# A change to a kernel

A Trainium2 kernel in raw Bass. Each change is traced through the code before it is run; then its result is given, and at the end why.

## The reference

~~~python
import numpy as np
import jax
import jax.numpy as jnp
def _softmax(x, axis=-1):
    return jax.nn.softmax(x, axis=axis)
def _gelu(x):
    return jax.nn.gelu(x, approximate=True)
def _silu(x):
    return jax.nn.silu(x)
def _sigmoid(x):
    return jax.nn.sigmoid(x)
def _layernorm(x, axis=-1, eps=1e-05):
    m = jnp.mean(x, axis=axis, keepdims=True)
    v = jnp.var(x, axis=axis, keepdims=True)
    return (x - m) / jnp.sqrt(v + eps)
def _scatter_add(tgt, idx, src, axis=0):
    return tgt.at[idx].add(src)
def _segment_sum(src, seg, n):
    return jax.ops.segment_sum(src, seg, n)
kernel_name = 'mk_xattn_seq_d1_seqx_r2_40f633'
def setup_inputs(seed: int=0):
    np.random.seed(seed)
    _w = jnp.asarray
    def _rec_inputs():
        import jax
        import jax.numpy as jnp
        _rk = jax.random.key(seed)
        x = -0.000719 + 1.001 * jax.random.normal(jax.random.fold_in(_rk, 1), (2, 2048, 640), jnp.float32)
        _lenS = 2048 - jax.random.randint(jax.random.fold_in(_rk, 7), (2,), 0, max(1, 2048 // 4) + 1, jnp.int32)
        _lenS2 = 154 - jax.random.randint(jax.random.fold_in(_rk, 8), (2,), 0, max(1, 154 // 4) + 1, jnp.int32)
        _ctx_2048P = jax.random.normal(jax.random.fold_in(_rk, 11), (2, 16, 1024), jnp.float32)
        _ctx_2048c = jax.random.dirichlet(jax.random.fold_in(_rk, 511), 0.3 * jnp.ones((16,), jnp.float32), (2, 154))
        _ctx_2048t = jnp.einsum('bsk,bkd->bsd', _ctx_2048c, _ctx_2048P)
        _ctx_2048t = _ctx_2048t * jax.lax.rsqrt(jnp.mean(jnp.square(_ctx_2048t)) + 1e-12) * 0.953939
        ctx_2048 = 0.00257118 + 0.99863 * (_ctx_2048t + 0.3 * jax.random.normal(jax.random.fold_in(_rk, 611), (2, 154, 1024), jnp.float32))
        fside_S_0 = jax.random.uniform(jax.random.fold_in(_rk, 12), (2048,), jnp.float32, 0.0, 0.999706)
        return (x, ctx_2048, fside_S_0)
    x, ctx_2048, fside_S_0 = _rec_inputs()
    def _L0_xattn_setup():
        import jax, jax.numpy as jnp
        import numpy as np
        HEADS = 20
        NUM_TOKENS = 4
        IP_SCALE = 1.0
        SEM_SCALE = 0.5
        RESCALE = 1.0
        EPS = 1e-12
        def _l2norm(x, axis=-1):
            n = jnp.sqrt(jnp.sum(x * x, axis=axis, keepdims=True))
            return x / jnp.maximum(n, EPS)
        key = jax.random.key(seed)
        ks = jax.random.split(key, 10)
        B, S, C = (2, 512, 640)
        T, E = (81, 1024)
        inp = {'hidden_states': jax.random.normal(ks[0], (B, S, C), jnp.float32), 'encoder_hidden_states': jax.random.normal(ks[1], (B, T, E), jnp.float32), 'spatial_mask': jax.random.uniform(ks[2], (S,), jnp.float32), 'W_q': jax.random.normal(ks[3], (C, C), jnp.float32) * C ** (-0.5), 'W_k': jax.random.normal(ks[4], (E, C), jnp.float32) * E ** (-0.5), 'W_v': jax.random.normal(ks[5], (E, C), jnp.float32) * E ** (-0.5), 'W_k_ip': jax.random.normal(ks[6], (E, C), jnp.float32) * E ** (-0.5), 'W_v_ip': jax.random.normal(ks[7], (E, C), jnp.float32) * E ** (-0.5), 'W_out': jax.random.normal(ks[8], (C, C), jnp.float32) * C ** (-0.5), 'b_out': jnp.zeros((C,), jnp.float32)}
        return inp
    _L0_xattn_all = _L0_xattn_setup()
    _L0_xattn_in = {k: v for k, v in _L0_xattn_all.items() if k in ('W_q', 'W_k', 'W_v', 'W_k_ip', 'W_v_ip', 'W_out', 'b_out')}
    del _L0_xattn_all
    return {'x': x, 'ctx_2048': ctx_2048, 'fside_S_0': fside_S_0, 'L0_xattn_W_q': _L0_xattn_in['W_q'], 'L0_xattn_W_k': _L0_xattn_in['W_k'], 'L0_xattn_W_v': _L0_xattn_in['W_v'], 'L0_xattn_W_k_ip': _L0_xattn_in['W_k_ip'], 'L0_xattn_W_v_ip': _L0_xattn_in['W_v_ip'], 'L0_xattn_W_out': _L0_xattn_in['W_out'], 'L0_xattn_b_out': _L0_xattn_in['b_out']}
def reference(x, ctx_2048, fside_S_0, L0_xattn_W_q, L0_xattn_W_k, L0_xattn_W_v, L0_xattn_W_k_ip, L0_xattn_W_v_ip, L0_xattn_W_out, L0_xattn_b_out):
    import jax
    import jax.numpy as jnp
    def _L0_xattn_ref(hidden_states, encoder_hidden_states, spatial_mask, W_q, W_k, W_v, W_k_ip, W_v_ip, W_out, b_out):
        import jax, jax.numpy as jnp
        import numpy as np
        HEADS = 20
        NUM_TOKENS = 4
        IP_SCALE = 1.0
        SEM_SCALE = 0.5
        RESCALE = 1.0
        EPS = 1e-12
        def _l2norm(x, axis=-1):
            n = jnp.sqrt(jnp.sum(x * x, axis=axis, keepdims=True))
            return x / jnp.maximum(n, EPS)
        B, S, C = hidden_states.shape
        H = HEADS
        Dh = C // H
        attn_scale = Dh ** (-0.5)
        residual = hidden_states
        text_ehs = encoder_hidden_states[:, :-NUM_TOKENS]
        ip_ehs = encoder_hidden_states[:, -NUM_TOKENS:]
        def heads(x):
            return x.reshape(B, -1, H, Dh).transpose(0, 2, 1, 3)
        q = heads(hidden_states @ W_q)
        k_t = heads(text_ehs @ W_k)
        v_t = heads(text_ehs @ W_v)
        scores_t = jnp.einsum('bhsd,bhtd->bhst', q, k_t) * attn_scale
        probs_t = jax.nn.softmax(scores_t, axis=-1)
        text_out = jnp.einsum('bhst,bhtd->bhsd', probs_t, v_t)
        text_out = text_out.transpose(0, 2, 1, 3).reshape(B, S, C)
        k_ip = heads(ip_ehs @ W_k_ip)
        v_ip = heads(ip_ehs @ W_v_ip)
        attn_scores = jnp.einsum('bhsd,bhnd->bhsn', q, k_ip) * attn_scale
        qsem = jnp.einsum('bhst,bte->bhse', probs_t, text_ehs)
        qsem = _l2norm(qsem)
        ip_n = _l2norm(ip_ehs)
        sem = jnp.einsum('bhse,bne->bhsn', qsem, ip_n)
        sem = jax.lax.stop_gradient(sem)
        fused = attn_scores + SEM_SCALE * sem
        probs_ip = jax.nn.softmax(fused, axis=-1)
        probs_ip = probs_ip * spatial_mask[None, None, :, None]
        ip_out = jnp.einsum('bhsn,bhnd->bhsd', probs_ip, v_ip)
        ip_out = ip_out.transpose(0, 2, 1, 3).reshape(B, S, C)
        out = text_out + IP_SCALE * ip_out
        out = out @ W_out + b_out
        out = out + residual
        return out / RESCALE
    x = _L0_xattn_ref(x, ctx_2048, fside_S_0, L0_xattn_W_q, L0_xattn_W_k, L0_xattn_W_v, L0_xattn_W_k_ip, L0_xattn_W_v_ip, L0_xattn_W_out, L0_xattn_b_out)
    return x
_drawn_inputs = setup_inputs
def setup_inputs(seed=0):
    import zlib
    import numpy as np
    out = dict(_drawn_inputs(seed))
    spreads = {'L0_xattn_b_out': (0.0, 0.1)}
    factors = {}
    for name, (base, spread) in spreads.items():
        noise = np.random.default_rng([zlib.crc32(name.encode()), seed]).standard_normal(out[name].shape)
        drawn = base * np.exp(spread * noise) if base else spread * noise
        out[name] = jnp.asarray(drawn.astype(out[name].dtype))
    for name, factor in factors.items():
        out[name] = (out[name] * factor).astype(out[name].dtype)
    return out
~~~

## The kernel

This version passes the check below. Parts that the changes do not touch are left out, as marked.

~~~python
from contextlib import ExitStack
import concourse.bass as bass
from concourse import mybir
F32 = mybir.dt.float32
F16 = mybir.dt.float16
ACT = mybir.ActivationFunctionType
ALU = mybir.AluOpType
AX_X = mybir.AxisListType.X
P = 128
HEADS = 20
NIP = 4
EPS = 1e-12
SEM_SCALE = 0.5
BANK_B, BANK_T, BANK_N, BANK_M = 0, 2, 4, 6
def repeated(ap, axis, n):
    shape = list(ap.shape)
    shape[axis] = n
    return ap.broadcast_to(shape)
def xattn_program(nc, x, ctx, mask, w_q, w_k, w_v, w_k_ip, w_v_ip, w_out, b_out, out):
    B, S, C = x.shape
    TA, E = ctx.shape[1:]
    T = TA - NIP
    TR = T - P
    D = C // HEADS
    SCALE = float(D) ** -0.5
    CC = C // P
    EC = E // P
    HG = P // D
    NG = HEADS // HG
    NPR = HEADS // 2
    TPB = S // P
    NT = B * TPB
    HALF = C // 2
    NHN = HEADS * NIP
    W = D + NIP + 1 + T
    W_A, W_Z, W_G = D, D + NIP, D + NIP + 1
    WR = W_G + TR
    HI, LO = 0, 1
    assert D == 32 and NG == CC == 5 and 0 < TR <= D and TA * 2 <= 512 and W * 2 <= 512
    C_REST = B * P
    C_IP = C_REST + B * 32
    C_IPN = C_IP + B * NIP
    C_ALL = C_IPN + B * NIP
    x_t = x.rearrange("b (t p) c -> (b t) p c", p=P)
    out_t = out.rearrange("b (t p) c -> (b t) p c", p=P)
    with ExitStack() as stack:
        def sb(name, shape, dt=F32):
            return stack.enter_context(nc.sbuf_tensor(name, shape, dt))
        def sem(name):
            return stack.enter_context(nc.semaphore(name))
        ps = stack.enter_context(nc.psum_tensor("ps", [P, 8, 512], F32))
# ... lines 52 to 68 left out
        AREA = 29200
        area = sb("area", [P, AREA])
        cut = [0]
        def part(rows, *dims, dt=F32):
            n = 1
            for d in dims:
                n *= d
            words = n if dt == F32 else (n + 1) // 2
            view = area[0:rows, cut[0]:cut[0] + words]
            cut[0] += words
            assert cut[0] <= AREA
            if dt != F32:
                view = view.bitcast(dt)
            if len(dims) == 1:
                return view
            names = "abcd"[:len(dims)]
            return view.rearrange(f"p ({' '.join(names)}) -> p {' '.join(names)}",
                                  **dict(zip(names[1:], dims[1:])))
# ... lines 87 to 94 left out
        mask_rows = part(TPB, P)
        vip_blk = part(P, B, CC * (NHN // CC + NHN))
        w_stage = part(P, 2, EC, C)
        wq_sb = part(P, CC, C)
        wo_sb = part(P, CC, C)
        k_nat = part(P, 2, B, NG, TA, dt=F16)
        g_nat = part(P, 2, B, W - D + 1, dt=F16)
# ... lines 102 to 108 left out
        rT = part(P, 2, 2, P, dt=F16)
        stats = part(P, 2, HEADS, W_G)
        text = part(P, HEADS, D)
        oT = part(P, 2, CC + 1, P, dt=F16)
        x_res = part(P, 2, C)
        y = part(P, 2, C)
        x_hat = part(P, C)
        x_junk = part(P, C)
        xT = part(P, 2, CC, P, dt=F16)
        q_hl = part(P, 2, CC * P, dt=F16)
        q_stack = part(P, 2, HG, NG * P, dt=F16)
        x_sq = part(P, 2)
        x_sqg = part(P, 2)
        x_rn = part(P, 2)
        row_n = part(P, 2)
        row_c = part(P, 2)
        s_max = part(P, 2, HG)
        s_bias = part(P, 2, HG)
        ege = part(P, 2, HEADS)
        ip_score = part(P, 2, HEADS, NIP)
        z_inv = part(P, HEADS)
        z_rho = part(P, HEADS)
        z_sq = part(P, HEADS)
        n_sq = part(P, HEADS)
        n_inv = part(P, HEADS)
        sem_raw = part(P, HEADS, NIP)
        fused = part(P, HEADS, NIP)
        f_max = part(P, HEADS)
        f_diff = part(P, HEADS, NIP)
        e_ip = part(P, HEADS, NIP)
        ip_sum = part(P, HEADS)
        ip_inv = part(P, HEADS)
        ip_w = part(P, HEADS)
        p_ip = part(P, P)
        (R_CTX, R_WK, R_WKI, R_WV, R_WVI, R_WQ, R_WO, KF, KIF, VF, AF, GF, G2F, WQF, WOF, C1, C2,
         RHO, WVF, YM, GSC, R_WVJ, SCR0, SCR1, SCR2, N_WVJ) = range(26)
        (N_CTX, N_WK, N_WKI, N_WV, N_WVI, N_WQ, N_WO, M0) = range(8)
        def F(k):
            return fac[:, k:k + 1]
        def N(k):
            return mx[:, k:k + 1]
        ld_ctx, ld_ip, ld_k, ld_v, ld_kip, ld_vip, ld_q, ld_out, ld_small = (
            sem(f"ld_{n}") for n in ("ctx", "ip", "k", "v", "kip", "vip", "q", "out", "small"))
        ident_ready, zeroed, half_ready, ident_zero, ip_sq_ready, ip_guard, ip_rn_ready, ip_nrm_ready = (
            sem(n) for n in ("ident_ready", "zeroed", "half_ready", "ident_zero", "ip_sq_ready",
                             "ip_guard", "ip_rn_ready", "ip_nrm_ready"))
        part_max, all_max, fac_link, fac_ready = (
            sem(n) for n in ("part_max", "all_max", "fac_link", "fac_ready"))
        job_done, job_act, job_dve = sem("job_done"), sem("job_act"), sem("job_dve")
        wsplit_hi, wsplit_lo, k_stacked, tables_ready = (
            sem(n) for n in ("wsplit_hi", "wsplit_lo", "k_stacked", "tables_ready"))
        ld_x = [sem("ld_x0"), sem("ld_x1")]
        ld_qs = [sem("ld_qs0"), sem("ld_qs1")]
        ld_res = [sem("ld_res0"), sem("ld_res1")]
        st_y = [sem("st_y0"), sem("st_y1")]
        xsq_ready, xsq_guard, xrn_ready, xhat_ready, rown_ready, rowc_ready = (
            sem(n) for n in ("xsq_ready", "xsq_guard", "xrn_ready", "xhat_ready", "rown_ready", "rowc_ready"))
        xT_psum, xT_hi, xT_lo, q_psum, q_hi, q_lo = (
            sem(n) for n in ("xT_psum", "xT_hi", "xT_lo", "q_psum", "q_hi", "q_lo"))
        scores, max_ready, bias_ready, e_ready, rest_scaled, rest_hi, rest_lo = (
            sem(n) for n in ("scores", "max_ready", "bias_ready", "e_ready", "rest_scaled", "rest_hi",
                             "rest_lo"))
        eT_psum, rT_psum, eT_hi, eT_lo, rT_ready, prod, stats_ready, dots = (
            sem(n) for n in ("eT_psum", "rT_psum", "eT_hi", "eT_lo", "rT_ready", "prod", "stats_ready", "dots"))
        z_link, z_ready, text_ready, nsq_ready, ninv_ready, chain = (
            sem(n) for n in ("z_link", "z_ready", "text_ready", "nsq_ready", "ninv_ready", "chain"))
        diff_ready, eip_ready, ipw_ready, pip_ready, pip_zero = (
            sem(n) for n in ("diff_ready", "eip_ready", "ipw_ready", "pip_ready", "pip_zero"))
        oT_psum, oT_hi, oT_lo, y_psum, y_ready, res_ready = (
            sem(n) for n in ("oT_psum", "oT_hi", "oT_lo", "y_psum", "y_ready", "res_ready"))
        block = stack.enter_context(nc.Block())
        jobs = [("ctxT", c, 0, "act" if c % 2 else "dve") for c in range(EC)]
        jobs += [("kT", g, 0, "both") for g in range(NG)]
        jobs += [("v", b, h, "both") for b in range(B) for h in range(2)]
        jobs += [("v_rest", h, 0, "both") for h in range(2)]
        jobs += [("kip", 0, 0, "both")]
        jobs += [("g", b, 0, "both") for b in range(B)] + [("g_rest", 0, 0, "both")]
        jobs += [("mask", 0, 0, "act"), ("vip", 0, 0, "act")]
        jobs += [("wv", b, h, "both") for b in range(B) for h in range(2)]
        def job_at(kind):
            return [k for k, j in enumerate(jobs) if j[0] == kind]
        def by_act(k):
            return sum(j[3] in ("act", "both") for j in jobs[:k + 1])
        def by_dve(k):
            return sum(j[3] in ("dve", "both") for j in jobs[:k + 1])
        def emptied(eng, k):
            if jobs[k][3] == "act":
                eng.wait_ge(job_act, by_act(k))
            else:
                eng.wait_ge(job_dve, by_dve(k))
        def prepared(eng):
            eng.wait_ge(job_done, len(jobs))
            eng.wait_ge(job_act, by_act(len(jobs) - 1))
            eng.wait_ge(job_dve, by_dve(len(jobs) - 1))
            eng.wait_ge(wsplit_lo, 2)
            eng.wait_ge(tables_ready, 1)
            eng.wait_ge(k_stacked, 16 * 4 * HG)
        NP, PPB = NT // 2, TPB // 2
        SEGMENTS = []
# ... lines 208 to 210 left out
        def tiles(eng):
            for lo, hi, b in SEGMENTS:
                if hi - lo == 1:
                    for u in range(2):
                        yield lo * 2 + u, u, b, lo == b * PPB
                else:
                    with eng.Fori(lo, hi) as pair:
                        for u in range(2):
                            yield pair * 2 + u, u, b, False
        def known(n):
            return isinstance(n, int)
        def before(n, k):
            return known(n) and n < k
        def loads_ahead(n):
            return not known(n) or n + 2 < NT
        @block.sync
        def _(sp):
# ... lines 228 to 238 left out
            def load_x(n, u):
                sp.dma_start(x_in[:, u, :], x_t[n]).then_inc(ld_x[u], 16)
# ... lines 241 to 254 left out
            def stack_queries(n, u):
                if not before(n, 2):
                    sp.wait_ge(scores, (n - 1) * NG)
                sp.wait_ge(q_hi, n + 1)
                sp.wait_ge(q_lo, n + 1)
                for hl in range(2):
                    for j in range(HG):
                        for k in (2 * hl, 2 * hl + 1):
                            sp.dma_start(q_stack[32 * k:32 * k + 32, u, j, :],
                                         q_hl[32 * j:32 * j + 32, hl, :]).then_inc(ld_qs[u], 16)
# ... lines 265 to 267 left out
            for n, u, _b, _f in tiles(sp):
# ... lines 269 to 277 left out
                if not before(n, 2):
                    sp.wait_ge(y_ready, n - 1)
                    sp.dma_start(out_t[n - 2], y[:, u, :]).then_inc(st_y[u], 16)
            sp.wait_ge(y_ready, NT - 2)
            sp.dma_start(x_res[:, 1, :], x_t[NT - 1]).then_inc(ld_res[1], 16)
            for n in (NT - 2, NT - 1):
                sp.wait_ge(y_ready, n + 1)
                sp.dma_start(out_t[n], y[:, n % 2, :]).then_inc(st_y[n % 2], 16)
            for k in range(2):
                sp.wait_ge(st_y[k], 16 * NT // 2)
        @block.gpsimd
        def _(pool):
# ... lines 290 to 303 left out
            def across(k, m):
                pool.wait_ge(part_max, k + 1)
                nc.gpsimd.partition_all_reduce(N(m), N(M0 + m), P, bass.bass_isa.ReduceOp.max
                                               ).then_inc(all_max, 1)
# ... lines 308 to 336 left out
            def norm_inverse(n):
                pool.wait_ge(nsq_ready, n + 1)
                nc.gpsimd.tensor_tensor(n_inv, n_sq, minus_half[:], ALU.pow).then_inc(ninv_ready, 1)
            def text_part(n, u):
                pool.wait_ge(z_ready, n + 1)
                if not before(n, 1):
                    pool.wait_ge(oT_psum, n)
                nc.gpsimd.tensor_tensor(text, stats[:, u, :, 0:D],
                                        repeated(z_rho.rearrange("p (h a) -> p h a", a=1), 2, D), ALU.mult
                                        ).then_inc(text_ready, 1)
            def residual(n, u):
                pool.wait_ge(ld_res[u], (n - u + 2) * 8)
                nc.gpsimd.tensor_tensor(x_res[:, u, :], x_res[:, u, :], bias_sb[:], ALU.add
                                        ).then_inc(res_ready, 1)
            def split_rest(i, g):
# ... lines 352 to 355 left out
                if not (known(i) and i < 1):
                    pool.wait_ge(rT_psum, i)
                nc.gpsimd.tensor_tensor(rest_up, src, up, ALU.mult).then_inc(rest_scaled, 1)
                nc.gpsimd.tensor_tensor(e_rest[:, :, HI], src, up, ALU.mult).then_inc(rest_hi, 1)
                pool.wait_ge(rest_scaled, i + 1)
                pool.wait_ge(rest_hi, i + 1)
# ... lines 362 to 382 left out
            def both(dst, src, k, rows=slice(0, P)):
                f = fac[rows, k:k + 1]
                if high:
                    return high(dst(HI), src, f)
                return low(dst(LO), src, f, dst(HI))
# ... lines 388 to 432 left out
        FACTORS = {"kT": 1, "v": 2, "v_rest": 2, "kip": 5, "g": 1, "g_rest": 1, "wv": 6}
        X_UP, Q_DOWN, P_UP = 2.0 ** 10, 2.0 ** -8, 2.0 ** 14
        @block.scalar
        def _(act):
            def copy(o, i, scale=1.0):
                return nc.scalar.activation(o, i, ACT.Copy, scale=scale)
            def split_weight(done, loaded, dst, src, factors, f):
                act.wait_ge(loaded, 16)
                act.wait_ge(fac_ready, factors)
                copy(dst, src, F(f)).then_inc(wsplit_hi, 1)
# ... lines 443 to 456 left out
            def row_squares(n, u):
                act.wait_ge(ld_x[u], (n - u + 2) * 8)
                if not before(n, 1):
                    act.wait_ge(xsq_guard, n)
                nc.scalar.activation(x_junk, x_in[:, u, :], ACT.Square, accum_out=x_sq[:, u:u + 1]
                                     ).then_inc(xsq_ready, 1)
            def x_high(n):
                act.wait_ge(xT_psum, n + 1)
                if not before(n, 1):
                    act.wait_ge(q_psum, n)
                copy(xT[:, HI], ps_m[:, 0:C].rearrange("p (c s) -> p c s", c=CC), X_UP
                     ).then_inc(xT_hi, 1)
            def q_high(n, u):
                act.wait_ge(q_psum, n + 1)
                if not before(n, 1):
                    act.wait_ge(ld_qs[1 - u], (n + u) * 128)
                copy(q_hl[:, HI, :], ps_m[:, 0:C], Q_DOWN).then_inc(q_hi, 1)
            def e_high(i, par):
                act.wait_ge(eT_psum, i + 1)
                if not (known(i) and i < 2):
                    act.wait_ge(prod, i - 1)
                copy(eT[:, par, HI, :], ps[:, BANK_T, :], P_UP).then_inc(eT_hi, 1)
            def copy_rest(i, par):
                act.wait_ge(rT_psum, i + 1)
                copy(rT[:, par].rearrange("p a s -> p (a s)"),
                     ps[:, BANK_T + 1, 0:P].bitcast(F16)).then_inc(rT_ready, 1)
            def copy_stats(i, g, u):
                act.wait_ge(dots, i + 1)
                src = ps[:, BANK_N:BANK_N + 2, 0:2 * W].rearrange("p b (h w) -> p b h w", h=2)
                dst = stats[:, u, g * HG:(g + 1) * HG, :].rearrange("p (b h) w -> p b h w", b=2)
                copy(dst, src[:, :, :, 0:W_G]).then_inc(stats_ready, 1)
            def exps(i, par, g, u):
                act.wait_ge(bias_ready, i + 1)
                if not (known(i) and i < NG):
                    act.wait_ge(dots, i - NG + 1)
                for j in range(HG):
                    src = ps[:, BANK_B + j // 2, (j % 2) * TA:(j % 2) * TA + T]
                    last = nc.scalar.activation(e[:, g, j, :], src, ACT.Exp, bias=s_bias[:, par, j:j + 1],
                                                scale=row_c[:, u:u + 1])
                last.then_inc(e_ready, 1)
            def exp_ip(n):
                act.wait_ge(diff_ready, n + 1)
                nc.scalar.activation(e_ip, f_diff, ACT.Exp).then_inc(eip_ready, 1)
            def out_high(n):
                act.wait_ge(oT_psum, n + 1)
                if not before(n, 1):
                    act.wait_ge(y_psum, 2 * n)
                copy(oT[:, HI], ps_m[:, 0:C + P].rearrange("p (c s) -> p c s", c=CC + 1)
                     ).then_inc(oT_hi, 1)
            for n in range(2):
                row_squares(n, n)
            for n in range(2):
                x_high(n)
                q_high(n, n)
            exps(0, 0, 0, 0)
            for n, u, _b, _f in tiles(act):
                for g in range(NG):
                    i = n * NG + g
                    par = (u * NG + g) % 2
                    if g == 4 and not before(n, 1):
                        exp_ip(n - 1)
                    e_high(i, par)
                    if g == 0 and not before(n, 2):
                        out_high(n - 2)
                    if not (known(i) and i == NT * NG - 1):
                        exps(i + 1, 1 - par, (g + 1) % NG, u if g < NG - 1 else 1 - u)
                    if g == 4 and loads_ahead(n):
                        q_high(n + 2, u)
                    copy_rest(i, par)
                    if g == 2 and loads_ahead(n):
                        x_high(n + 2)
                    if not (known(i) and i < 1):
                        copy_stats(i - 1, (g - 1) % NG, u if g >= 1 else 1 - u)
                    if g == 0 and loads_ahead(n):
                        row_squares(n + 2, u)
            copy_stats(NT * NG - 1, NG - 1, 1)
            out_high(NT - 2)
            exp_ip(NT - 1)
            out_high(NT - 1)
        @block.vector
        def _(dve):
            def ts(o, i, s1, s2=None, op0=ALU.mult, op1=None):
                if s2 is None:
                    return nc.vector.tensor_scalar(o, i, s1, None, op0)
                return nc.vector.tensor_scalar(o, i, s1, s2, op0, op1 or ALU.mult)
            def low_part(o, i, f, high):
                return nc.vector.scalar_tensor_tensor(out=o, in0=i, scalar=f, in1=high, op0=ALU.mult,
                                                      op1=ALU.subtract)
            links = [0]
            def link(ins):
                links[0] += 1
                ins.then_inc(fac_link, 1)
                dve.wait_ge(fac_link, links[0])
            def largest(dst, src):
                return nc.vector.tensor_reduce(dst, src, axis=AX_X, op=ALU.max, apply_absolute_value=True)
            def magnitude(m, k, src, r):
                if src is not None:
                    flat = src.rearrange("p a n -> p (a n)")
                    largest(N(M0 + m), flat).then_inc(part_max, 1)
                dve.wait_ge(all_max, k + 1)
                link(ts(N(m), N(m), 1e-15, op0=ALU.max))
                link(nc.vector.reciprocal(F(r), N(m)))
            dve.wait_ge(ld_ip, 16 * B)
            nc.vector.tensor_tensor_reduce(out=ip_nrm, in0=ip_raw, in1=ip_raw, scale=1.0,
                                           scalar=0.0, op0=ALU.mult, op1=ALU.add,
                                           accum_out=ip_sq).then_inc(ip_sq_ready, 1)
            dve.wait_ge(ip_sq_ready, 1)
            ts(ip_sqg, ip_sq, EPS * EPS, op0=ALU.max).then_inc(ip_guard, 1)
            link(nc.vector.memset(fac[:, SCR0:SCR2 + 1], 0.0))
            dve.wait_ge(ld_ctx, 32 * B)
            link(largest(fac[0:P, SCR0:SCR0 + 1], ctx_main.rearrange("p a n -> p (a n)")))
# ... lines 568 to 622 left out
            for k in range(len(jobs)):
# ... lines 624 to 626 left out
                if kind == "mask":
                    dve.wait_ge(job_dve, by_dve(k))
                    dve.wait_ge(zeroed, 6)
                    for hl in range(2):
                        for b in range(B):
                            src = g_nat[:, hl, b:b + 1, 0:W - D]
                            nc.vector.tensor_copy(t_main[:, hl, b, :, D:W], repeated(src, 1, HEADS))
                            for q in range(4):
                                rows, r = slice(32 * q, 32 * q + TR), slice(32 * b, 32 * b + TR)
                                vr = v_rest[r, hl, :].rearrange("p (n h d) -> p n h d", h=2, d=D)
                                nc.vector.tensor_copy(t_rest[rows, hl, b, :, q % 2, 0:D], vr[:, :, q % 2, :])
                                last = nc.vector.tensor_copy(
                                    t_rest[rows, hl, b, :, q % 2, D:WR],
                                    repeated(g_rest[r, hl:hl + 1, 0:WR - D], 1, NPR))
# ... lines 641 to 644 left out
                if who == "both":
                    dve.wait_ge(job_act, by_act(k))
                    dve.wait_ge(fac_ready, FACTORS[kind])
                empty(k, None, low_part, nc.vector.tensor_copy
                      ).then_inc(job_dve, 1)
            prepared(dve)
            def row_factors(n, u):
                dve.wait_ge(xrn_ready, n + 1)
                if not before(n, 2):
                    dve.wait_ge(e_ready, (n - 1) * NG)
                nc.vector.reciprocal(row_n[:, u:u + 1], x_rn[:, u:u + 1]).then_inc(rown_ready, 1)
                dve.wait_ge(rown_ready, n + 1)
                ts(row_c[:, u:u + 1], row_n[:, u:u + 1], F(C1)).then_inc(rowc_ready, 1)
            def x_low(n):
                dve.wait_ge(xT_hi, n + 1)
                low_part(xT[:, LO], ps_m[:, 0:C].rearrange("p (c s) -> p c s", c=CC), X_UP, xT[:, HI]
                         ).then_inc(xT_lo, 1)
            def q_low(n):
                dve.wait_ge(q_hi, n + 1)
                low_part(q_hl[:, LO, :], ps_m[:, 0:C], Q_DOWN, q_hl[:, HI, :]).then_inc(q_lo, 1)
            def maxima(i, par, g, u):
                dve.wait_ge(scores, i + 1)
                src = ps[:, BANK_B:BANK_B + 2, 0:2 * TA].rearrange("p b (h t) -> p b h t", h=2)
                nc.vector.tensor_reduce(s_max[:, par, :].rearrange("p (b h) -> p b h", b=2),
                                        src[:, :, :, 0:T], axis=AX_X, op=ALU.max).then_inc(max_ready, 1)
                ts(ip_score[:, u, g * HG:(g + 1) * HG, :].rearrange("p (b h) n -> p b h n", b=2),
                   src[:, :, :, T:TA], row_n[:, u:u + 1], F(C2))
                dve.wait_ge(max_ready, i + 1)
                ts(s_bias[:, par, :], s_max[:, par, :], row_c[:, u:u + 1], -1.0).then_inc(bias_ready, 1)
            def e_low(i, par):
                dve.wait_ge(eT_hi, i + 1)
                low_part(eT[:, par, LO, :], ps[:, BANK_T, :], P_UP, eT[:, par, HI, :]).then_inc(eT_lo, 1)
            def group_dots(i, g, u):
                dve.wait_ge(prod, i + 1)
                for j in range(HG):
                    lo = (j % 2) * W + W_G
                    last = nc.vector.tensor_tensor_reduce(
                        out=e[:, g, j, :], in0=ps[:, BANK_N + j // 2, lo:lo + T], in1=e[:, g, j, :],
                        scale=1.0, scalar=0.0, op0=ALU.mult, op1=ALU.add,
                        accum_out=ege[:, u, g * HG + j:g * HG + j + 1])
                last.then_inc(dots, 1)
            CH = 6
            def tail_a(n, u):
                z = stats[:, u, :, W_Z]
                dve.wait_ge(stats_ready, (n + 1) * NG)
                if not before(n, 1):
                    dve.wait_ge(text_ready, n)
                nc.vector.tensor_tensor(z_sq, z, z, ALU.mult).then_inc(chain, 1)
                nc.vector.reciprocal(z_inv, z).then_inc(z_link, 1)
                dve.wait_ge(chain, n * CH + 1)
                dve.wait_ge(dots, (n + 1) * NG)
                nc.vector.scalar_tensor_tensor(out=n_sq, in0=z_sq, scalar=F(GSC), in1=ege[:, u, :],
                                               op0=ALU.mult, op1=ALU.max).then_inc(nsq_ready, 1)
                dve.wait_ge(z_link, n + 1)
                ts(z_rho, z_inv, F(RHO)).then_inc(z_ready, 1)
            def tail_b(n, u):
                dve.wait_ge(ninv_ready, n + 1)
                nc.vector.tensor_tensor(sem_raw, stats[:, u, :, W_A:W_Z],
                                        repeated(n_inv.rearrange("p (h a) -> p h a", a=1), 2, NIP), ALU.mult
                                        ).then_inc(chain, 1)
                dve.wait_ge(chain, n * CH + 2)
                nc.vector.scalar_tensor_tensor(out=fused, in0=sem_raw, scalar=SEM_SCALE * 2.0 ** -14,
                                               in1=ip_score[:, u], op0=ALU.mult, op1=ALU.add
                                               ).then_inc(chain, 1)
                dve.wait_ge(chain, n * CH + 3)
                nc.vector.tensor_reduce(f_max, fused, axis=AX_X, op=ALU.max).then_inc(chain, 1)
                dve.wait_ge(chain, n * CH + 4)
                nc.vector.tensor_tensor(f_diff, fused, repeated(f_max.rearrange("p (h a) -> p h a", a=1), 2, NIP),
                                        ALU.subtract).then_inc(diff_ready, 1)
            def tail_c(n, col):
                dve.wait_ge(eip_ready, n + 1)
                nc.vector.reduce_sum(ip_sum, e_ip, AX_X).then_inc(chain, 1)
                dve.wait_ge(chain, n * CH + 5)
                nc.vector.reciprocal(ip_inv, ip_sum).then_inc(chain, 1)
                dve.wait_ge(chain, n * CH + 6)
                ts(ip_w, ip_inv, mask_sb[:, col], P_UP).then_inc(ipw_ready, 1)
                dve.wait_ge(ipw_ready, n + 1)
                if not before(n, 1):
                    dve.wait_ge(oT_psum, n)
                nc.vector.tensor_tensor(
                    p_ip[:, 0:NHN].rearrange("p (h n) -> p h n", n=NIP), e_ip,
                    repeated(ip_w.rearrange("p (h a) -> p h a", a=1), 2, NIP), ALU.mult
                ).then_inc(pip_ready, 1)
            def out_low(n):
                dve.wait_ge(oT_hi, n + 1)
                nc.vector.tensor_tensor(oT[:, LO], ps_m[:, 0:C + P].rearrange("p (c s) -> p c s", c=CC + 1),
                                        oT[:, HI], ALU.subtract).then_inc(oT_lo, 1)
            def add_residual(n, u):
                dve.wait_ge(y_psum, 2 * (n + 1))
                dve.wait_ge(res_ready, n + 1)
                if not before(n, 2):
                    dve.wait_ge(st_y[u], (n - u) * 8)
                nc.vector.scalar_tensor_tensor(
                    out=y[:, u, :].rearrange("p (b n) -> p b n", b=2), in0=ps[:, BANK_M:BANK_M + 2, 0:HALF],
                    scalar=F(YM), in1=x_res[:, u, :].rearrange("p (b n) -> p b n", b=2),
                    op0=ALU.mult, op1=ALU.add).then_inc(y_ready, 1)
            dve.wait_ge(pip_zero, 1)
            for n in range(2):
                row_factors(n, n)
            for n in range(2):
                x_low(n)
                q_low(n)
            dve.wait_ge(rowc_ready, 2)
            maxima(0, 0, 0, 0)
            for n, u, b, _f in tiles(dve):
                for g in range(NG):
                    i = n * NG + g
                    par = (u * NG + g) % 2
                    if not (known(i) and i == NT * NG - 1):
                        if g == NG - 1:
                            dve.wait_ge(rowc_ready, n + 2)
                        maxima(i + 1, 1 - par, (g + 1) % NG, u if g < NG - 1 else 1 - u)
                    if g == 2 and not before(n, 2):
                        add_residual(n - 2, u)
                    if g == 3 and loads_ahead(n):
                        x_low(n + 2)
                    e_low(i, par)
                    if g == 0 and not before(n, 2):
                        out_low(n - 2)
                    if g == 4 and loads_ahead(n):
                        row_factors(n + 2, u)
                        q_low(n + 2)
                    if not (known(i) and i < 1):
                        group_dots(i - 1, (g - 1) % NG, u if g >= 1 else 1 - u)
                    if g == 1 and not before(n, 1):
                        tail_a(n - 1, 1 - u)
                    if g == 3 and not before(n, 1):
                        tail_b(n - 1, 1 - u)
                    if g == 4 and not before(n, 1):
                        within = (n - 1) % TPB if known(n) else n - 1 - b * TPB
                        tail_c(n - 1, bass.ds(within, 1))
            n = NT - 1
            group_dots(NT * NG - 1, NG - 1, 1)
            out_low(n - 1)
            add_residual(n - 1, 0)
            tail_a(n, 1)
            tail_b(n, 1)
            tail_c(n, bass.ds(TPB - 1, 1))
            out_low(n)
            add_residual(n, 1)
        PASSES = ((HI, HI), (HI, LO), (LO, HI))
        @block.tensor
        def _(pe):
            pe.wait_ge(ident_ready, 2)
            pe.wait_ge(ld_ctx, 32 * B)
            def run_job(k):
                kind, a, h, _ = jobs[k]
                bank = ps[:, k % 4, :]
                if k >= 4:
                    emptied(pe, k - 4)
# ... lines 795 to 807 left out
                if kind == "wv":
                    pe.wait_ge(ld_out, 16)
                    emptied(pe, job_at("vip")[0])
                    for c in range(CC):
                        last = nc.tensor.matmul(bank[:, 0:HALF], vip_blk[:, a, c * NHN:c * NHN + P],
                                                wo_sb[:, c, h * HALF:(h + 1) * HALF],
                                                start=(c == 0), stop=(c == CC - 1))
                    return last
                if k == job_at("kT")[0]:
# ... lines 817 to 821 left out
                if kind in ("kip", "vip"):
                    slot = 0 if kind == "kip" else 1
                    for g in range(CC):
                        for c in range(EC):
                            last = nc.tensor.matmul(
# ... lines 827 to 851 left out
            def transpose_x(n):
                pe.wait_ge(xhat_ready, n + 1)
                for c in range(CC):
                    last = nc.tensor.transpose(ps_m[:, c * P:(c + 1) * P], x_hat[:, c * P:(c + 1) * P], ident[:])
                last.then_inc(xT_psum, 1)
            def queries(n, chunks):
                if 0 in chunks:
                    pe.wait_ge(xT_lo, n + 1)
                for k in chunks:
                    for w_part, x_part in PASSES:
                        for c in range(CC):
                            first = (w_part, x_part) == PASSES[0] and c == 0
                            final = (w_part, x_part) == PASSES[-1] and c == CC - 1
                            last = nc.tensor.matmul(
                                ps_m[:, k * P:(k + 1) * P], wq_hl[:, w_part, c, k * P:(k + 1) * P],
                                xT[:, x_part, c, :], start=(first and k in (0, 4)), stop=final,
                                skip_group_check=True)
                if chunks[-1] == CC - 1:
                    last.then_inc(q_psum, 1)
            def group_scores(i, g, u, b):
                for j in range(HG):
                    last = nc.tensor.matmul(ps[:, BANK_B + j // 2, (j % 2) * TA:(j % 2 + 1) * TA],
                                            q_stack[:, u, j, g * P:(g + 1) * P], k_tab[:, b, j, g, :],
                                            start=(j % 2 == 0), stop=True, skip_group_check=True)
                last.then_inc(scores, 1)
            def transpose_out(n):
                pe.wait_ge(text_ready, n + 1)
                pe.wait_ge(pip_ready, n + 1)
                for c in range(CC):
                    nc.tensor.transpose(ps_m[:, c * P:(c + 1) * P], text[:, c * HG:(c + 1) * HG, :], ident[:])
                nc.tensor.transpose(ps_m[:, C:C + P], p_ip, ident[:]).then_inc(oT_psum, 1)
            def output_product(n, h, b):
                cols = slice(h * HALF, (h + 1) * HALF)
                dst = ps[:, BANK_M + h, 0:HALF]
                for o_part, w_part in PASSES:
                    if h == 0 and (o_part, w_part) == PASSES[0]:
                        pe.wait_ge(oT_lo, n + 1)
                    for c in range(CC):
                        nc.tensor.matmul(dst, oT[:, o_part, c, :], wo_hl[:, w_part, c, cols],
                                         start=((o_part, w_part) == PASSES[0] and c == 0), stop=False)
                    last = nc.tensor.matmul(dst, oT[:, o_part, CC, :], wv_hl[:, w_part, b, cols],
                                            start=False, stop=((o_part, w_part) == PASSES[-1]))
                last.then_inc(y_psum, 1)
            def main_product(i, par, g, b):
                pe.wait_ge(eT_hi, i + 1)
                pe.wait_ge(rT_ready, i + 1)
                if not (known(i) and i < 1):
                    pe.wait_ge(stats_ready, i)
                for pr in range(2):
                    for e_part, t_part in PASSES:
                        if pr == 0 and e_part == LO:
                            pe.wait_ge(eT_lo, i + 1)
                        for hh in range(2):
                            j = 2 * pr + hh
                            nc.tensor.matmul(ps[:, BANK_N + pr, hh * W:(hh + 1) * W],
                                             eT[:, par, e_part, j * P:(j + 1) * P],
                                             t_main[:, t_part, b, g * HG + j, :],
                                             start=(hh == 0 and (e_part, t_part) == PASSES[0]), stop=False,
                                             skip_group_check=True)
                    dst = ps[:, BANK_N + pr, 0:2 * W].rearrange("p (h w) -> p h w", h=2)[:, :, 0:WR]
                    for t_part in range(2):
                        last = nc.tensor.matmul(dst, rT[:, par, pr, :], t_rest[:, t_part, b, 2 * g + pr],
                                                start=False, stop=(t_part == 1), skip_group_check=True)
                last.then_inc(prod, 1)
            def transpose_main(i, g):
                if not (known(i) and i < 1):
                    pe.wait_ge(eT_lo, i)
                for j in range(HG):
                    last = nc.tensor.transpose(ps[:, BANK_T, j * P:(j + 1) * P], e[:, g, j, TR:T], ident[:])
                last.then_inc(eT_psum, 1)
            def transpose_rest(i):
                pe.wait_ge(rest_lo, i + 1)
                for pr in range(2):
                    last = nc.tensor.transpose(
                        ps[:, BANK_T + 1, pr * P // 2:(pr + 1) * P // 2].bitcast(F16),
                        e_rest[:, pr].rearrange("p a h t -> p (a h t)"), ident16[:])
                last.then_inc(rT_psum, 1)
# ... lines 929 to 931 left out
            for n in range(2):
                if n:
                    pe.wait_ge(q_lo, n)
                transpose_x(n)
                queries(n, range(CC))
            pe.wait_ge(ld_qs[0], 256)
            pe.wait_ge(q_lo, 2)
            group_scores(0, 0, 0, 0)
            for n, u, b, first_pair in tiles(pe):
                for g in range(NG):
                    i = n * NG + g
                    par = (u * NG + g) % 2
                    pe.wait_ge(e_ready, i + 1)
                    if not (known(i) and i == NT * NG - 1):
                        nb = b
                        if g == NG - 1:
                            pe.wait_ge(ld_qs[1 - u], (n + u + 2) * 128)
                            if known(n):
                                nb = (n + 1) // TPB
                        group_scores(i + 1, (g + 1) % NG, u if g < NG - 1 else 1 - u, nb)
                    transpose_main(i, g)
                    if g == 0 and not before(n, 2):
                        if known(n) and n + 1 >= NT:
                            pe.wait_ge(y_ready, n - 2)
                        else:
                            pe.wait_ge(q_lo, n + 2)
                        transpose_out(n - 2)
                    if g == 4 and loads_ahead(n):
                        queries(n + 2, (3, 4))
                    if not (known(i) and i < 1):
                        pb = b - 1 if first_pair and b and u == 0 and g == 0 else b
                        main_product(i - 1, 1 - par, (g - 1) % NG, pb)
                    transpose_rest(i)
                    if g < 2 and not before(n, 2):
                        pb = b - 1 if first_pair and b else b
                        output_product(n - 2, g, pb)
                    if g == 2 and loads_ahead(n):
                        if not before(n, 2):
                            pe.wait_ge(y_ready, n - 1)
                        elif n == 1:
                            pe.wait_ge(q_lo, 3)
                        transpose_x(n + 2)
                    if g == 3 and loads_ahead(n):
                        queries(n + 2, (0, 1, 2))
            main_product(NT * NG - 1, 1, NG - 1, B - 1)
            for n in (NT - 2, NT - 1):
                pe.wait_ge(y_ready, n)
                transpose_out(n)
                output_product(n, 0, B - 1)
                output_product(n, 1, B - 1)
_INS = ["x", "ctx_2048", "fside_S_0", "L0_xattn_W_q", "L0_xattn_W_k", "L0_xattn_W_v",
        "L0_xattn_W_k_ip", "L0_xattn_W_v_ip", "L0_xattn_W_out", "L0_xattn_b_out"]
def kernel(**inputs):
    import numpy as np
    import concourse.bacc as bacc
    from concourse.bass_utils import run_bass_kernel_spmd
    nc = bacc.Bacc("TRN2", target_bir_lowering=False, num_devices=1)
    arrays, args = {}, []
    for name in _INS:
        a = np.ascontiguousarray(inputs[name])
        arrays[f"in_{name}"] = a
        args.append(nc.dram_tensor(f"in_{name}", a.shape, mybir.dt.from_np(a.dtype),
                                   kind="ExternalInput").ap())
    shape = tuple(inputs["x"].shape)
    out = nc.dram_tensor("out", shape, F32, kind="ExternalOutput").ap()
# ... lines 997 to 1000 left out
~~~

## The check

Each version is built for the chip and then run in the instruction-level simulator with its race detector on. The run must end, and the outputs must be finite and agree with the reference within bounds. A version can fail by a data race, a semaphore race, a deadlock, NaN or inf, wrong values, a read of memory that it has not written, or a refusal by the build. The simulator fills memory that was never written with NaN and refuses most reads of bytes that still belong to an earlier tile.

## Change 1, to the kernel above

~~~diff
--- before.py
+++ after.py
@@ -513,22 +513,22 @@
                 for g in range(NG):
                     i = n * NG + g
                     par = (u * NG + g) % 2
-                    if g == 4 and not before(n, 1):
-                        exp_ip(n - 1)
+                    if g == 0 and not before(n, 1) and not (known(n) and n + 1 >= NT):
+                        q_high(n + 1, 1 - u)
+                    if g == 1 and not before(n, 2):
+                        out_high(n - 2)
+                    if g == 4 and loads_ahead(n):
+                        x_high(n + 2)
                     e_high(i, par)
-                    if g == 0 and not before(n, 2):
-                        out_high(n - 2)
                     if not (known(i) and i == NT * NG - 1):
                         exps(i + 1, 1 - par, (g + 1) % NG, u if g < NG - 1 else 1 - u)
-                    if g == 4 and loads_ahead(n):
-                        q_high(n + 2, u)
                     copy_rest(i, par)
-                    if g == 2 and loads_ahead(n):
-                        x_high(n + 2)
                     if not (known(i) and i < 1):
                         copy_stats(i - 1, (g - 1) % NG, u if g >= 1 else 1 - u)
                     if g == 0 and loads_ahead(n):
                         row_squares(n + 2, u)
+                    if g == 4 and not before(n, 1):
+                        exp_ip(n - 1)
             copy_stats(NT * NG - 1, NG - 1, 1)
             out_high(NT - 2)
             exp_ip(NT - 1)
@@ -754,25 +754,26 @@
                         if g == NG - 1:
                             dve.wait_ge(rowc_ready, n + 2)
                         maxima(i + 1, 1 - par, (g + 1) % NG, u if g < NG - 1 else 1 - u)
-                    if g == 2 and not before(n, 2):
+                    if g == 0 and not before(n, 1) and not (known(n) and n + 1 >= NT):
+                        q_low(n + 1)
+                    if g == 1 and not before(n, 2):
+                        out_low(n - 2)
+                    if g == 3 and not before(n, 2):
                         add_residual(n - 2, u)
-                    if g == 3 and loads_ahead(n):
+                    if g == 4 and loads_ahead(n):
                         x_low(n + 2)
                     e_low(i, par)
-                    if g == 0 and not before(n, 2):
-                        out_low(n - 2)
-                    if g == 4 and loads_ahead(n):
-                        row_factors(n + 2, u)
-                        q_low(n + 2)
+                    if g == 1 and not before(n, 1):
+                        tail_a(n - 1, 1 - u)
+                    if g == 4 and not before(n, 1):
+                        tail_b(n - 1, 1 - u)
                     if not (known(i) and i < 1):
                         group_dots(i - 1, (g - 1) % NG, u if g >= 1 else 1 - u)
-                    if g == 1 and not before(n, 1):
-                        tail_a(n - 1, 1 - u)
-                    if g == 3 and not before(n, 1):
-                        tail_b(n - 1, 1 - u)
                     if g == 4 and not before(n, 1):
                         within = (n - 1) % TPB if known(n) else n - 1 - b * TPB
                         tail_c(n - 1, bass.ds(within, 1))
+                    if g == 4 and loads_ahead(n):
+                        row_factors(n + 2, u)
             n = NT - 1
             group_dots(NT * NG - 1, NG - 1, 1)
             out_low(n - 1)
@@ -950,29 +951,26 @@
                                 nb = (n + 1) // TPB
                         group_scores(i + 1, (g + 1) % NG, u if g < NG - 1 else 1 - u, nb)
                     transpose_main(i, g)
+                    if not (known(i) and i < 1):
+                        pb = b - 1 if first_pair and b and u == 0 and g == 0 else b
+                        main_product(i - 1, 1 - par, (g - 1) % NG, pb)
+                    transpose_rest(i)
                     if g == 0 and not before(n, 2):
                         if known(n) and n + 1 >= NT:
                             pe.wait_ge(y_ready, n - 2)
                         else:
                             pe.wait_ge(q_lo, n + 2)
                         transpose_out(n - 2)
-                    if g == 4 and loads_ahead(n):
-                        queries(n + 2, (3, 4))
-                    if not (known(i) and i < 1):
-                        pb = b - 1 if first_pair and b and u == 0 and g == 0 else b
-                        main_product(i - 1, 1 - par, (g - 1) % NG, pb)
-                    transpose_rest(i)
-                    if g < 2 and not before(n, 2):
-                        pb = b - 1 if first_pair and b else b
-                        output_product(n - 2, g, pb)
-                    if g == 2 and loads_ahead(n):
+                    if g in (1, 2) and not before(n, 2):
+                        output_product(n - 2, g - 1, b - 1 if first_pair and b else b)
+                    if g == 3 and loads_ahead(n):
                         if not before(n, 2):
                             pe.wait_ge(y_ready, n - 1)
                         elif n == 1:
                             pe.wait_ge(q_lo, 3)
                         transpose_x(n + 2)
-                    if g == 3 and loads_ahead(n):
-                        queries(n + 2, (0, 1, 2))
+                    if g == 4 and loads_ahead(n):
+                        queries(n + 2, range(CC))
             main_product(NT * NG - 1, 1, NG - 1, B - 1)
             for n in (NT - 2, NT - 1):
                 pe.wait_ge(y_ready, n)
~~~

### Trace

1. The hunks, in order.
   - Scalar loop: `q_high` moves from g 4 (tile n+2) to g 0 (tile n+1). `out_high` moves from g 0 to g 1, `x_high` from g 2 to g 4, and `exp_ip` from the start to the end of g 4. Touched: `ps_m` (banks 6 and 7), `q_hl`, `oT`, `xT`, `e_ip`; `q_hi`, `oT_hi`, `xT_hi`, `eip_ready`.
   - Vector loop: `q_low` moves to g 0, `out_low` to g 1, `add_residual` from g 2 to g 3, and `x_low` from g 3 to g 4. `tail_a` stays in g 1 but goes ahead of `group_dots`. `tail_b` moves from g 3 to g 4, and `row_factors` to the end of g 4. Touched: `ip_score`, `stats`, `row_n`, `row_c`, `y` and the `chain` counts.
   - Tensor loop: `main_product` and `transpose_rest` go ahead of `transpose_out`. `output_product` moves to g 1 and 2, `transpose_x` to g 3, and all of `queries` to g 4.

2. Query counts. The prologue still does `q_high(0)` and `q_high(1)`. Tile 0 skips the new call; tile 1 g 0 does `q_high(2)`; tile NT-2 does `q_high(NT-1)`; tile NT-1 skips it. A looped tile is never in the last pair; `loads_ahead` relies on this. `q_low` has the same condition, so every tile is done once.
   `q_high(n+1, 1-u)` waits for `ld_qs[u]` at (n+2-u)*128. Each tile adds 16 DMAs * 16 = 256 to its semaphore, so that value is exactly the stack of tile n. `q_hl` is free when it is rewritten.

3. Banks 6 and 7, middle tile n.
   - g 0: `q_high(n+1)` and `q_low(n+1)` read them; `transpose_out(n-2)` waits for `q_lo` n+2, which is `q_low(n+1)`.
   - g 1: `out_high` and `out_low` read, and `output_product` h 0 waits for `oT_lo` n-1. Half 1 follows in g 2.
   - g 3: `add_residual(n-2)` raises `y_ready` to n-1, and `transpose_x(n+2)` waits for that.
   - g 4: `x_high` and `x_low` read, and `queries` waits for `xT_lo` n+3.
   - At tile 0, g 3 follows the prologue wait `q_lo` 2; at tile 1 the wait is `q_lo` 3. At tile NT-1, `y_ready` NT-3 covers `add_residual(NT-4)`. Each tenant is read out before the next writes, so no bank conflict appears.

4. Does the tensor queue block in g 4? `queries` needs `xT_lo` n+3, so `x_low`, so `x_high`, so `xT_psum` from g 3. Neither `x_high` nor `x_low` waits on anything the tensor engine issues in g 4 behind `queries`. In g 0 of the next tile `q_high` needs `q_psum` from the end of g 4, issued after `transpose_rest`. That wants `rest_lo` from gpsimd, whose `split_rest` is partly left out, but `e_ready` and `rT_psum`, which it waits for, were raised earlier. No printed cycle.

5. Sync queue. `stack_queries(n+2)` now completes around tile n+1 g 0. Its first users are the scores issued in tile n+1 g 4, which wait for `ld_qs[u]` at (n+4-u)*128. The per-tile lines of sync and gpsimd are left out, so their exact order cannot be checked. Nothing printed needs the stack earlier than that.

6. `tail_a(n-1)` ahead of `group_dots(nNG)` in g 1: it needs `dots` n*NG, raised by `group_dots(nNG-1)` in g 0, and `stats_ready` n*NG, raised by `copy_stats` in tile n g 0. Both precede it.

7. `exp_ip(n-1)` at the end of scalar g 4 waits for `diff_ready` n, which `tail_b` raises in vector g 4 before `group_dots`. `copy_stats(i-1)` waits for `dots` i, which comes after `tail_b`, and `tail_b` wants only `ninv_ready` and its own chain. `tail_c` then gets `eip_ready` n. These waits close.

8. `row_factors(n+2, u)` rewrites `row_c[u]` after `e_ready` (n+1)*NG, when all exponentials of tile n are over. `maxima` for tile n+1 uses the other slot and needs `rowc_ready` n+2, raised in tile n-1.

9. What does the moved `tail_b(n-1, 1-u)` read, and who rewrites it? It reads `stats[:, 1-u]` and, in `fused`, `in1=ip_score[:, u]` with its argument 1-u, so `ip_score[:, 1-u]` of tile n-1.
   - `stats` slot 1-u is next written by `copy_stats` for tile n+1, in tile n+1. It is safe.
   - `ip_score` is written by `maxima`: `ts(ip_score[:, u, g * HG:(g + 1) * HG, :]...)`. The call is `maxima(i + 1, 1 - par, (g + 1) % NG, u if g < NG - 1 else 1 - u)`. At g 4 the arguments are group 0 and slot 1-u, for tile n+1.

   Take n=1, u=1, g=4: i=9, so the call is maxima(10) for tile 2, group 0, slot 0, and it fills `ip_score[:, 0, 0:4, :]`. It is issued first in the vector body of g 4. Then `tail_b(0, 0)` reads `ip_score[:, 0]`, expecting tile 0. Heads 0 to 3 now hold tile 2's scores. Before the change `tail_b` ran in g 3, when the newest `maxima` was group 4 of slot u, and the slot was intact.

10. Is it a race or a settled wrong value? Both accesses are on the vector queue, which the Trainium skill calls strict FIFO. The skill also says a same-engine read after write needs a semaphore or an intervening op. Here `sem_raw`, issued after the `ip_score` write, increments `chain`, and `fused` waits for `n * CH + 2`, so the overwrite has finished. The order is fixed and wrong. It stays finite.

11. Extent. At n=2, slot 1 receives tile 3's group 0 before `tail_b(1, 1)`. It repeats in every tile up to NT-2. At NT-1 the last `maxima` is skipped, so tile NT-2 is right, as is NT-1 after the loop. Tile 0 to NT-3, heads 0 to 3, get softmax weights over the four image tokens built from another tile's query rows. Those raw scores are of order one and unrelated, so `p_ip`, then the output through `wv_hl`, shifts in 4 of 20 heads on nearly all rows, far above rounding in this hi/lo split scheme.

12. Weighing. The bank 6/7 rotation, query stacking and chain waits close on the printed lines. The left-out sync and gpsimd orders leave a small chance of a hang, but no cycle was found. The certain fault is the `ip_score` overwrite by `maxima` ahead of `tail_b` in g 4. The forecast is a run that ends with finite but wrong outputs.

Verdict before the run: it gives wrong values (chance of passing: 4 in 100).

### Result

The version gave wrong values.

~~~text
output 0 (2, 2048, 640): relative error 8.573e-02 (under 2e-2 is asked for); farthest at (0, 91, 626): 1.0840882062911987 for 2.2433860301971436
~~~

## Trying a fix

Step 9 found this fault: in vector g 4, `maxima` fills heads 0 to 3 of `ip_score[:, 1 - u]` before `tail_b(n - 1, 1 - u)` reads that slot. The message's 8.573e-02 and its farthest row (0, 91, 626), in tile 0, agree with it. `tail_b` must precede that `maxima`.

~~~diff
--- before.py
+++ after.py
@@ -751,4 +751,6 @@
                     i = n * NG + g
                     par = (u * NG + g) % 2
+                    if g == 4 and not before(n, 1):
+                        tail_b(n - 1, 1 - u)
                     if not (known(i) and i == NT * NG - 1):
                         if g == NG - 1:
@@ -766,6 +768,4 @@
                     if g == 1 and not before(n, 1):
                         tail_a(n - 1, 1 - u)
-                    if g == 4 and not before(n, 1):
-                        tail_b(n - 1, 1 - u)
                     if not (known(i) and i < 1):
                         group_dots(i - 1, (g - 1) % NG, u if g >= 1 else 1 - u)
~~~

`tail_b` keeps its place in g 4 but now reads all of `ip_score[:, 1 - u]` before `maxima` rewrites group 0. Its `chain` counts do not change, and `diff_ready` still precedes `exp_ip`. The new risk is its wait for `ninv_ready` n ahead of `maxima`: `nsq_ready` comes from g 1, but the gpsimd order is partly left out. The old code also waited before the g 4 `maxima`, so a hang is unlikely. No second wrong value appears in the printed lines. Chance of passing: 93 in 100.

The patched version passed the check.

The run confirms that reading `ip_score` before the g 4 `maxima` cures the fault; the patched version was not run on a chip. Nothing in the vector body lies between the end of g 3 and the new place, so the change's delay of `tail_b` is in effect given up, and `maxima` again waits behind `ninv_ready`. The end of g 3 would serve equally. The rest of the rotation stays.

## Why change 1 failed

The deciding rule comes from the code: two slots alternate by tile, so a slot must be read before the tile two later first writes it. Before the change, the g 3 placement of `tail_b` ensured this, since `maxima` was still filling the other slot there.

A chip would be harmed too (not run there). The Trainium skill calls the VectorE queue strict FIFO, and `sem_raw` with its `chain` wait lies between the overwrite and the read.

The trace in hindsight. The forecast was right. Step 9 decided it, step 10 made the order fixed, and step 11 bounded the damage. Step 11's "of order one" for the raw scores was an estimate; the result shows that the effect exceeds the bound of 2e-2. Steps 4, 5 and 12 left a hang open because sync and gpsimd lines are left out. The values were compared, so the run ended, and the patched version keeps the same bank rotation and ends too. No second fault showed.

To carry over. When a consumer of a two-slot buffer is moved later in a software-pipelined loop, list every call that now precedes it in the body and evaluate its slot argument, including the wrap at the last group where the slot flips to the next tile's.
